# A change to a kernel

A Trainium2 kernel in raw Bass. Each change is traced through the code before it is run; then its result is given, and at the end why.

## The inputs

From the reference program:

~~~python
kernel_name = 'mk_xattn_ffn_d2_seqx_r4_0efcf5'
~~~

The reference program's inputs, by name, type and shape:

~~~text
x: float32 [4, 1024, 256]
ctx_512: float32 [4, 77, 128]
L0_xattn_Wq: float32 [256, 256]
L0_xattn_bq: float32 [256]
L0_xattn_Wk: float32 [128, 256]
L0_xattn_bk: float32 [256]
L0_xattn_Wv: float32 [128, 256]
L0_xattn_bv: float32 [256]
L0_xattn_Wo: float32 [256, 256]
L0_xattn_bo: float32 [256]
L0_ffn_wg: float32 [256, 8]
L0_ffn_w1: float32 [8, 256, 512]
L0_ffn_w3: float32 [8, 256, 512]
L0_ffn_w2: float32 [8, 512, 256]
L1_xattn_Wq: float32 [256, 256]
L1_xattn_Wkv: float32 [512, 128]
L1_xattn_Wo: float32 [256, 256]
L1_ffn_router_W: float32 [256, 15]
L1_ffn_router_b: float32 [15]
L1_ffn_sW1: float32 [256, 256]
L1_ffn_sb1: float32 [256]
L1_ffn_sW2: float32 [256, 256]
L1_ffn_sb2: float32 [256]
L1_ffn_eW1: float32 [15, 256, 256]
L1_ffn_eb1: float32 [15, 256]
L1_ffn_eW2: float32 [15, 256, 256]
L1_ffn_eb2: float32 [15, 256]
~~~

## The kernel

This version passes the check below. Parts that the changes do not touch are left out, as marked.

~~~python
from contextlib import ExitStack
import concourse.bass as bass
from concourse import mybir
ALU = mybir.AluOpType
ACT = mybir.ActivationFunctionType
F32 = mybir.dt.float32
F32R = mybir.dt.float32r
I32 = mybir.dt.int32
BF16 = mybir.dt.bfloat16
AX_X = mybir.AxisListType.X
P = 128
BATCH, SEQ, D = 4, 1024, 256
TOK = BATCH * SEQ
NT = TOK // P
GT = 4
GN = GT * P
NG = TOK // GN
DC = D // P
KV, CTX = 77, 128
H, DH = 16, 16
HC = H // DC
# ... lines 22 to 24 left out
BLK = 256
NBLK = (TOP * TOK + E1 * (BLK - 1)) // BLK
BANK = 512
class Sem:
    def __init__(self, handle):
        self.handle, self.value = handle, 0
    def mark(self, by):
        self.value += by
        return (self, self.value)
class Lane:
    def __init__(self):
        self.steps, self.seen = [], {}
    def wait(self, *marks):
        for m in marks:
            if m is not None and self.seen.get(m[0], 0) < m[1]:
                self.seen[m[0]] = m[1]
                self.steps.append(lambda eng, m=m: eng.wait_ge(m[0].handle, m[1]))
    def do(self, call, sem=None, by=1):
        if sem is None:
            self.steps.append(call)
            return None
        self.steps.append(lambda eng: call(eng).then_inc(sem.handle, by))
        return sem.mark(by)
# ... lines 48 to 50 left out
class Banks:
    def __init__(self, tensors):
        self.tensors, self.free, self.n = tensors, [None] * len(tensors), 0
    def take(self):
        i = self.n % len(self.tensors)
        self.n += 1
        return i, self.tensors[i], self.free[i]
    def release(self, i, mark):
        self.free[i] = mark
def interleave(*streams):
    live = [[g, n] for g, n in streams]
    while live:
        for item in list(live):
            for _ in range(item[1]):
                try:
                    next(item[0])
                except StopIteration:
                    live.remove(item)
                    break
def f(ap):
    return ap.bitcast(F32)
def build(nc, A, out):
    pe, act, dve, pool, sp = (Lane() for _ in range(5))
    ctx = ExitStack()
    names = {}
    def sem(name):
        if name not in names:
            names[name] = Sem(ctx.enter_context(nc.semaphore("s_" + name)))
        return names[name]
    def sb(stack, name, shape, dt=F32):
        return stack.enter_context(nc.sbuf_tensor(name, shape, dt))
    with ctx:
        bank = [ctx.enter_context(nc.psum_tensor(f"bank{i}", [P, BANK], F32)) for i in range(8)]
        x_sb = sb(ctx, "x_sb", [P, NT, D])
        ident = sb(ctx, "ident", [P, P])
        neg_half = sb(ctx, "neg_half", [P, GT])
# ... lines 87 to 89 left out
        acc_d = nc.dram_tensor("acc_scratch", (TOK, D), F32, kind="Internal").ap()
        s_const = sem("const")
        zero = pool.do(lambda e: e.memset(ident[:, :], 0.0), s_const)
        pool.wait(zero)
        pool.do(lambda e: e.affine_select(out=ident[:, :], in_=ident[:, :], compare_op=ALU.not_equal, fill=1.0,
                                          base=0, pattern=[[-1, P]], channel_multiplier=1), s_const)
        const_done = pool.do(lambda e: e.memset(neg_half[:, :], -0.5), s_const)
        x_in = A["x"].rearrange("b (t p) d -> p (b t) d", p=P)
        x_ready = []
        for g in range(NG):
            x_ready.append([sp.do(lambda e, g=g: e.dma_start(x_sb[:, g * GT:(g + 1) * GT, :],
                                                             x_in[:, g * GT:(g + 1) * GT, :]), sem(f"x_io{g}"), 16)])
        def rows(d):
            return d.rearrange("(t p) d -> p t d", p=P)
        def end_phase():
            for lane in (pe, act, dve, pool, sp):
                lane.do(lambda e: e.drain(), phase_end)
            for lane in (pe, act, dve, pool, sp):
                lane.wait((phase_end, phase_end.value))
        def split_weights(stack, name, source, shape, stage, arrived):
            hi, lo = sb(stack, name + "_hi", shape, F32R), sb(stack, name + "_lo", shape, F32R)
            pool.wait(arrived)
            m = pool.do(lambda e: e.tensor_copy(hi[:], stage), sem("weights"))
            pool.wait(m)
            m = pool.do(lambda e: e.tensor_tensor(lo[:], stage, f(hi[:]), ALU.subtract), sem("weights"))
            return hi, lo, m
        def matmul3(o, w_hi, w_lo, x_hi, x_lo, first, last, done=None):
# ... lines 117 to 142 stand in the diff
                i, w, bank_free = banks.take()
                pe.wait(bank_free, src_ready, const_done)
                for j in range(GT):
                    m = pe.do(lambda e, w=w, c=c, j=j: e.transpose(w[:, j * P:(j + 1) * P],
                                                                   src[:, j, c * P:(c + 1) * P], ident[:, :]),
                              sem(what + "_T") if j == GT - 1 else None)
                act.wait(m, *free)
                m = act.do(lambda e, w=w, c=c: e.activation(hi[:, c, :], w[:, :], ACT.Copy), sem(what + "_hi"))
                dve.wait(m, *free)
                m = dve.do(lambda e, w=w, c=c: e.tensor_tensor(lo[:, c, :], w[:, :], f(hi[:, c, :]), ALU.subtract),
                           sem(what + "_lo"))
                banks.release(i, m)
                marks.append(m)
                yield
            return marks[-1]
# ... lines 158 to 166 stand in the diff
                kaug = sb(st, n + "kaug", [P, H, BATCH, KV], F32R)
                kblk = sb(st, n + "kblk", [P, DC, BATCH, HC, KV], F32R)
                vaug = sb(st, n + "vaug", [KV, BATCH, H, DH + 1])
# ... lines 170 to 308 stand in the diff
                                        c == 0, c == DC - 1, sem("attn_q_p"))
                        M["q_p", g] = m
# ... lines 311 to 335 stand in the diff
                                    kblk[:, m_, b, hs, :].rearrange("p h s -> p (h s)"), start=True, stop=True),
                                    sem("attn_max_p"))
                                M["max_p", g] = m
                                h0 = m_ * HC + half * HC // 2
                                dve.wait(m, mark("nmaxT_p", g - 1))
                                m = dve.do(lambda e, w=w, j=j, h0=h0: e.tensor_reduce(
# ... lines 342 to 348 stand in the diff
                    for j in range(GT):
                        m = pe.do(lambda e, w=w, j=j: e.transpose(w[0:H, j * P:(j + 1) * P], nmax[:, j, :],
                                                                 ident[:, :]), sem("attn_nmaxT_p"))
                    M["nmaxT_p", g] = m
                    dve.wait(m, mark("qaug", g - 1))
# ... lines 354 to 435 stand in the diff
            st = ExitStack()
            with st:
                n = "e0_"
                score = sb(st, n + "score", [P, NT, E0])
                slot = sb(st, n + "slot", [P, NT, E0])
                acc_in = []
                with ExitStack() as s2:
                    work = Banks([bank[i] for i in range(3)])
                    xn = sb(s2, n + "xn", [P, NT, D])
                    ln_tmp = (sb(s2, n + "stats", [P, 2, GT, 6]), sb(s2, n + "mv", [P, 2, GT, 2]),
                              sb(s2, n + "rstd", [P, 2, 2, GT]))
                    xT = [sb(s2, n + f"xT{i}", [P, DC, GN]) for i in range(2)]
                    wg = sb(s2, n + "wg", [P, DC, E0])
                    lg = sb(s2, n + "lg", [P, NT, E0])
                    pr = sb(s2, n + "pr", [P, NT, E0])
                    red = sb(s2, n + "red", [P, 3, NT])
                    s_gate = sem(n + "gate")
                    wg_in = sp.do(lambda e: e.dma_start(wg[:], A["L0_ffn_wg"].rearrange("(c p) n -> p c n", p=P)),
                                  sem(n + "wg"), 16)
                    logits = bank[7]
                    xT_used = [None, None]
                    for g in range(NG):
                        ts = slice(g * GT, (g + 1) * GT)
                        sp.wait(*xr[g])
                        acc_in.append(sp.do(lambda e, ts=ts: e.dma_start(rows(acc_d)[:, ts, :], x_sb[:, ts, :]),
                                            sem(f"x_io{g}"), 16))
                        ln = layernorm(g, ln_tmp, xn[:, ts, :], xr[g], [])
                        sp.wait(ln)
                        xn_out = sp.do(lambda e, ts=ts: e.dma_start(rows(xn_d)[:, ts, :], xn[:, ts, :]),
                                       sem("xn_out"), 16)
                        for c in range(DC):
                            i, w, bf = work.take()
                            pe.wait(bf, ln)
                            for j in range(GT):
                                m = pe.do(lambda e, w=w, g=g, c=c, j=j: e.transpose(
                                    w[:, j * P:(j + 1) * P], xn[:, g * GT + j, c * P:(c + 1) * P], ident[:, :]),
                                    sem(n + "xT_p") if j == GT - 1 else None)
                            act.wait(m, xT_used[g % 2])
                            m = act.do(lambda e, w=w, g=g, c=c: e.activation(xT[g % 2][:, c, :], w[:, :], ACT.Copy),
                                       sem(n + "xT"))
                            work.release(i, m)
# ... lines 477 to 492 left out
                    m = act.do(lambda e: e.activation(lg[:], lg[:], ACT.Exp), sem(n + "exp"))
# ... lines 494 to 503 left out
        NCH = P // E0
        CHT = NT // NCH
        CHN = CHT * P
        def select_tokens(s2, n, pr, score, slot, ready):
# ... lines 508 to 517 left out
            before = sb(s2, n + "before", [P, E0, NCH])
# ... lines 519 to 527 left out
            for sgn, base in ((1, 0), (-1, NCH - 1)):
                m = pool.do(lambda e, sgn=sgn, base=base: e.affine_select(
                    out=same[:], in_=same[:], compare_op=ALU.is_ge, fill=0.0, base=base,
                    pattern=[[-sgn * NCH, E0], [0, NCH]], channel_multiplier=sgn), k)
                pool.wait(m)
            m = pool.do(lambda e: e.affine_select(out=before[:], in_=same[:], compare_op=ALU.is_gt, fill=0.0, base=0,
                                                  pattern=[[NCH, E0], [1, NCH]], channel_multiplier=-1), k)
# ... lines 535 to 538 left out
            dve.wait(ready)
# ... lines 540 to 620 left out
        def ffn_blocks(st, n, score, slot, xn_out, acc_in):
# ... lines 622 to 629 left out
            xT = [(sb(st, n + f"xs_hi{i}", [P, DC, GN], F32R), sb(st, n + f"xs_lo{i}", [P, DC, GN], F32R))
# ... lines 631 to 637 left out
            stage = sb(st, n + "stage", [P, sum(cols)])
# ... lines 639 to 653 left out
            def mark(*k):
                return M.get(k)
# ... lines 656 to 668 left out
            def lists(e):
                dve.wait(slots_done, iota_done, mark("list_p", e - 1))
# ... lines 671 to 684 left out
                for s0 in range(0, NT, LT):
                    b = s0 // LT % 2
                    dve.wait(mark("in_row_p", b))
# ... lines 688 to 709 left out
            def gather(i):
                e, half = divmod(i, NBE)
                pool.wait(xn_out, M["ids", e], mark("xs", i - 3))
# ... lines 713 to 719 left out
            def weights(e):
                at = 0
                for k, name in enumerate(("w1", "w3", "w2")):
                    src = A["L0_ffn_" + name][e].rearrange("(c p) n -> p c n", p=P)
                    dst = stage[:, at:at + cols[k]].rearrange("p (c n) -> p c n", c=src.shape[1])
                    sp.wait(mark("w", e - 1, k))
                    arrived = sp.do(lambda q, dst=dst, src=src: q.dma_start(dst, src), sem(n + "stage" + name), 16)
                    hi, lo = (t[:, at:at + cols[k]] for t in wts[e % 2])
                    raw = stage[:, at:at + cols[k]]
                    act.wait(arrived, mark("y_p", (e - 1) * NBE - 1))
                    m = act.do(lambda q, hi=hi, raw=raw: q.activation(hi, raw, ACT.Copy), sem(n + "w_hi"))
                    pool.wait(m)
                    M["w", e, k] = pool.do(lambda q, hi=hi, lo=lo, raw=raw: q.tensor_tensor(lo, raw, f(hi),
                                                                                           ALU.subtract), sem(n + "w"))
# ... lines 734 to 738 left out
            def load(i):
                e, half = divmod(i, NBE)
                dve.wait(M["xg", i], M["weight", e], mark("xT", i - 1))
                for j in range(GT):
                    m = dve.do(lambda q, j=j: q.tensor_scalar(xs[:, j, :], xg[i % 3][:, j, :],
                                                              weight[:, e, half * GT + j:half * GT + j + 1], None,
                                                              ALU.mult), sem(n + "xs"))
                M["xs", i] = m
                m = yield from transpose_split(tb, xs, m, xT[i % 2][0], xT[i % 2][1], [mark("h_p", i - 2)], n + "x")
                M["xT", i] = m
            def hidden(i):
# ... lines 750 to 752 left out
                for m_ in range(HCH):
# ... lines 754 to 756 left out
                    for k, w, bf in ((0, wa, fa), (1, wb, fb)):
                        pe.wait(bf, M["xT", i], M["w", e, k])
# ... lines 759 to 761 left out
                        if k == 0:
                            act.wait(m, mark("h32", i, m_ - 2) if m_ > 1 else mark("h32", i - 1, m_ + HCH - 2))
# ... lines 764 to 767 left out
                    dve.wait(m, ms, mark("h_hi", i, m_ - 2) if m_ > 1 else mark("h_hi", i - 1, m_ + HCH - 2))
                    m = dve.do(lambda q, w=wb, m_=m_: q.tensor_tensor(h32[m_ % 2][:], silu[m_ % 2][:], w[:, :],
                                                                     ALU.mult), sem(n + "h32"))
# ... lines 771 to 781 left out
            def output(i):
                e, half = divmod(i, NBE)
                h_hi, h_lo = hT[i % 2]
                for j in range(GT):
                    iy, w, bf = yb.take()
                    ts = slice(j * P, (j + 1) * P)
# ... lines 788 to 812 left out
            for i in range(NB + 1):
# ... lines 814 to 818 left out
                streams = []
# ... lines 820 to 831 left out
            for g in range(NG):
                ts = slice(g * GT, (g + 1) * GT)
# ... lines 834 to 836 left out
        def experts_relu(xr):
# ... lines 838 to 843 left out
            with st:
# ... lines 845 to 848 left out
                bias = sb(st, n + "bias", [P, 2, D], F32R)
# ... lines 850 to 856 left out
                def mark(*k):
                    return M.get(k)
# ... lines 859 to 862 left out
                              sb(s2, n + "rstd", [P, 2, 2, GT]))
# ... lines 864 to 895 left out
                                      sem(n + "bias"), 16)
# ... lines 897 to 1270 left out
        xr = attention(0, A["L0_xattn_Wq"], A["L0_xattn_Wk"], A["L0_xattn_Wv"], A["L0_xattn_Wo"], A["L0_xattn_bq"],
                       A["L0_xattn_bk"], A["L0_xattn_bv"], A["L0_xattn_bo"], x_ready)
        x_back = []
        experts_swiglu(xr)
        xr = attention(1, A["L1_WqT"], A["L1_WkT"], A["L1_WvT"], A["L1_WoT"], None, None, None, None,
                       x_back)
# ... lines 1277 to 1318 left out
~~~

## The check

Each version is built for the chip and then run in the instruction-level simulator with its race detector on. The run must end, and the outputs must be finite and agree with the reference within bounds. A version can fail by a data race, a semaphore race, a deadlock, NaN or inf, wrong values, a read of memory that it has not written, or a refusal by the build. The simulator fills memory that was never written with NaN and refuses most reads of bytes that still belong to an earlier tile.

## Change 1, to the kernel above

~~~diff
--- before.py
+++ after.py
@@ -117,26 +117,38 @@
             pe.do(lambda e: e.matmul(o, w_hi, x_hi, start=first, stop=False))
             pe.do(lambda e: e.matmul(o, w_lo, x_hi, start=False, stop=False))
             return pe.do(lambda e: e.matmul(o, w_hi, x_lo, start=False, stop=last), done)
-        def layernorm(g, tmp, xn, ready, free):
+        def layernorm_steps(g, tmp, xn, ready, free):
             b = g % 2
             stats, mv, rstd = tmp
             dve.wait(*ready)
             for j in range(GT):
                 m = dve.do(lambda e, j=j: e.bn_stats(stats[:, b, j, :], x_sb[:, g * GT + j, :]), sem("ln_stats"))
+                if j % 2:
+                    yield
             dve.wait(m)
             for j in range(GT):
                 m = dve.do(lambda e, j=j: e.bn_aggr(mv[:, b, j, :], stats[:, b, j, :]), sem("ln_stats"))
             dve.wait(m)
             m = dve.do(lambda e: e.tensor_scalar(rstd[:, b, 0, :], mv[:, b, :, 1], EPS, None, ALU.add), sem("ln_var"))
             pool.wait(m, const_done)
-            m = pool.do(lambda e: e.tensor_tensor(rstd[:, b, 1, :], rstd[:, b, 0, :], neg_half[:, :], ALU.pow),
-                        sem("ln_rstd"))
-            dve.wait(m, *free)
+            rstd_done = pool.do(lambda e: e.tensor_tensor(rstd[:, b, 1, :], rstd[:, b, 0, :], neg_half[:, :], ALU.pow),
+                                sem("ln_rstd"))
+            yield
+            dve.wait(rstd_done, *free)
             for j in range(GT):
                 m = dve.do(lambda e, j=j: e.tensor_scalar(xn[:, j, :], x_sb[:, g * GT + j, :], mv[:, b, j, 0:1],
                                                           rstd[:, b, 1, j:j + 1], ALU.subtract, ALU.mult),
                            sem("ln_out"))
+                if j % 2:
+                    yield
             return m
+        def layernorm(*args):
+            steps = layernorm_steps(*args)
+            while True:
+                try:
+                    next(steps)
+                except StopIteration as end:
+                    return end.value
         def transpose_split(banks, src, src_ready, hi, lo, free, what):
             marks = []
             for c in range(DC):
@@ -158,9 +170,7 @@
         def attention(L, wq_d, wk_d, wv_d, wo_d, bq_d, bk_d, bv_d, bo_d, xr):
             st = ExitStack()
             with st:
-                work = Banks([bank[i] for i in range(4)])
-                smax = Banks([bank[i] for i in range(4, 6)])
-                sexp = Banks([bank[i] for i in range(6, 8)])
+                work, sexp, pv = Banks(bank[0:4]), Banks(bank[4:6]), Banks(bank[6:8])
                 n = f"a{L}_"
                 ln_tmp = (sb(st, n + "stats", [P, 2, GT, 6]), sb(st, n + "mv", [P, 2, GT, 2]),
                           sb(st, n + "rstd", [P, 2, 2, GT]))
@@ -170,139 +180,146 @@
                 qb = sb(st, n + "qb", [P, 4 * DC])
                 wq_hi, wq_lo = sb(st, n + "wq_hi", [P, DC, D], F32R), sb(st, n + "wq_lo", [P, DC, D], F32R)
                 wo_hi, wo_lo = sb(st, n + "wo_hi", [P, DC, D], F32R), sb(st, n + "wo_lo", [P, DC, D], F32R)
-                with ExitStack() as s2:
-                    stage = sb(s2, n + "stage", [P, 2 * DC, D])
-                    wk = sb(s2, n + "wk", [P, D])
-                    wv = sb(s2, n + "wv", [P, D])
-                    ctx_sb = sb(s2, n + "ctx", [KV, BATCH, CTX])
-                    ctxT = sb(s2, n + "ctxT", [P, BATCH, KV])
-                    k_hi = sb(s2, n + "k_hi", [P, DC, BATCH * KV], F32R)
-                    k_lo = sb(s2, n + "k_lo", [P, DC, BATCH * KV], F32R)
-                    pair = sb(s2, n + "pair", [P, 2])
-                    head = sb(s2, n + "head", [P, HC])
-                    bvb = sb(s2, n + "bvb", [KV, D])
-                    def load(dst, src, name):
-                        return sp.do(lambda e: e.dma_start(dst, src), sem("attn_in_" + name), 16)
-                    ctx_in = load(ctx_sb[:], A["ctx_512"].rearrange("b s c -> s b c"), "ctx")
-                    wk_in = load(wk[:], wk_d, "wk")
-                    wv_in = load(wv[:], wv_d, "wv")
-                    wq_in = load(stage[:, 0:DC, :], wq_d.rearrange("(c p) n -> p c n", p=P), "wq")
-                    wo_in = load(stage[:, DC:2 * DC, :], wo_d.rearrange("(c p) n -> p c n", p=P), "wo")
-                    if bq_d is not None:
-                        bq_in = load(qb[:, 0:DC], bq_d, "bq")
-                        bk_in = load(qb[:, DC:2 * DC], bk_d, "bk")
-                        bv_in = load(bvb[:], bv_d.rearrange("(a n) -> a n", a=1).broadcast_to([KV, D]), "bv")
+                stage = sb(st, n + "stage", [P, 2 * DC, D])
+                wk = sb(st, n + "wk", [P, D])
+                wv = sb(st, n + "wv", [P, D])
+                ctx_sb = sb(st, n + "ctx", [KV, BATCH, CTX])
+                ctxT = sb(st, n + "ctxT", [P, BATCH, KV])
+                k_hi = sb(st, n + "k_hi", [P, DC, BATCH * KV], F32R)
+                k_lo = sb(st, n + "k_lo", [P, DC, BATCH * KV], F32R)
+                pair = sb(st, n + "pair", [P, 2])
+                head = sb(st, n + "head", [P, HC])
+                bvb = sb(st, n + "bvb", [KV, D])
+                bob = sb(st, n + "bob", [P, D])
+                def load(dst, src, name):
+                    return sp.do(lambda e: e.dma_start(dst, src), sem("attn_in_" + name), 16)
+                ctx_in = load(ctx_sb[:], A["ctx_512"].rearrange("b s c -> s b c"), "ctx")
+                wk_in = load(wk[:], wk_d, "wk")
+                wv_in = load(wv[:], wv_d, "wv")
+                wq_in = load(stage[:, 0:DC, :], wq_d.rearrange("(c p) n -> p c n", p=P), "wq")
+                wo_in = load(stage[:, DC:2 * DC, :], wo_d.rearrange("(c p) n -> p c n", p=P), "wo")
+                if bq_d is not None:
+                    bq_in = load(qb[:, 0:DC], bq_d, "bq")
+                    bk_in = load(qb[:, DC:2 * DC], bk_d, "bk")
+                    bo_in = load(bob[:], bo_d.rearrange("(a n) -> a n", a=1).broadcast_to([P, D]), "bo")
+                    bv_in = load(bvb[:], bv_d.rearrange("(a n) -> a n", a=1).broadcast_to([KV, D]), "bv")
+                else:
+                    bq_in = bk_in = dve.do(lambda e: e.memset(qb[:], 0.0), sem("attn_bias"))
+                    bv_in = dve.do(lambda e: e.memset(bvb[:], 0.0), sem("attn_bias"))
+                pool.do(lambda e: e.memset(pair[:], 1.0), sem("attn_mask"))
+                m = pool.do(lambda e: e.memset(head[:], 1.0), sem("attn_mask"))
+                pool.wait(m)
+                m = pool.do(lambda e: e.affine_select(out=head[:], in_=head[:], compare_op=ALU.is_ge, fill=0.0,
+                                                      base=0, pattern=[[-DH, HC]], channel_multiplier=1),
+                            sem("attn_mask"))
+                pool.wait(m)
+                m = pool.do(lambda e: e.affine_select(out=head[:], in_=head[:], compare_op=ALU.is_ge, fill=0.0,
+                                                      base=DH - 1, pattern=[[DH, HC]], channel_multiplier=-1),
+                            sem("attn_mask"))
+                head_done = m
+                dve.wait(m)
+                m = dve.do(lambda e: e.tensor_reduce(pair[:], head[:].rearrange("p (a i) -> p i a", i=2),
+                                                     AX_X, ALU.add), sem("attn_mask2"))
+                pair_done = m
+                for part, (hi, lo), arrived in ((0, (wq_hi, wq_lo), wq_in), (1, (wo_hi, wo_lo), wo_in)):
+                    src = stage[:, part * DC:(part + 1) * DC, :]
+                    pool.wait(arrived)
+                    m = pool.do(lambda e, hi=hi, src=src: e.tensor_copy(hi[:], src), sem("attn_w"))
+                    pool.wait(m)
+                    m = pool.do(lambda e, hi=hi, lo=lo, src=src: e.tensor_tensor(lo[:], src, f(hi[:]), ALU.subtract),
+                                sem("attn_w"))
+                    if part == 0:
+                        wq_done = m
                     else:
-                        bq_in = bk_in = dve.do(lambda e: e.memset(qb[:], 0.0), sem("attn_bias"))
-                        bv_in = dve.do(lambda e: e.memset(bvb[:], 0.0), sem("attn_bias"))
-                    pool.do(lambda e: e.memset(pair[:], 1.0), sem("attn_mask"))
-                    m = pool.do(lambda e: e.memset(head[:], 1.0), sem("attn_mask"))
-                    pool.wait(m)
-                    m = pool.do(lambda e: e.affine_select(out=head[:], in_=head[:], compare_op=ALU.is_ge, fill=0.0,
-                                                          base=0, pattern=[[-DH, HC]], channel_multiplier=1),
-                                sem("attn_mask"))
-                    pool.wait(m)
-                    m = pool.do(lambda e: e.affine_select(out=head[:], in_=head[:], compare_op=ALU.is_ge, fill=0.0,
-                                                          base=DH - 1, pattern=[[DH, HC]], channel_multiplier=-1),
-                                sem("attn_mask"))
-                    dve.wait(m)
-                    m = dve.do(lambda e: e.tensor_reduce(pair[:], head[:].rearrange("p (a i) -> p i a", i=2),
-                                                         AX_X, ALU.add), sem("attn_mask2"))
-                    mask_done = m
-                    for part, (hi, lo), arrived in ((0, (wq_hi, wq_lo), wq_in), (1, (wo_hi, wo_lo), wo_in)):
-                        src = stage[:, part * DC:(part + 1) * DC, :]
-                        pool.wait(arrived)
-                        m = pool.do(lambda e, hi=hi, src=src: e.tensor_copy(hi[:], src), sem("attn_w"))
-                        pool.wait(m)
-                        w_done = pool.do(lambda e, hi=hi, lo=lo, src=src: e.tensor_tensor(lo[:], src, f(hi[:]),
-                                                                                         ALU.subtract), sem("attn_w"))
+                        wo_done = m
+                i, w, bf = work.take()
+                pe.wait(bf, ctx_in, const_done)
+                for b in range(BATCH):
+                    m = pe.do(lambda e, b=b, w=w: e.transpose(w[:, b * KV:(b + 1) * KV], ctx_sb[:, b, :],
+                                                              ident[0:KV, 0:KV]), sem("attn_ctxT_p"))
+                act.wait(m)
+                ctxT_done = act.do(lambda e, w=w: e.activation(ctxT[:].rearrange("p b s -> p (b s)"),
+                                                               w[:, 0:BATCH * KV], ACT.Copy), sem("attn_ctxT"))
+                work.release(i, ctxT_done)
+                k_done = []
+                for m_ in range(DC):
                     i, w, bf = work.take()
-                    pe.wait(bf, ctx_in, const_done)
-                    for b in range(BATCH):
-                        m = pe.do(lambda e, b=b, w=w: e.transpose(w[:, b * KV:(b + 1) * KV], ctx_sb[:, b, :],
-                                                                  ident[0:KV, 0:KV]), sem("attn_ctxT_p"))
-                    act.wait(m)
-                    ctxT_done = act.do(lambda e, w=w: e.activation(ctxT[:].rearrange("p b s -> p (b s)"),
-                                                                   w[:, 0:BATCH * KV], ACT.Copy), sem("attn_ctxT"))
-                    work.release(i, ctxT_done)
-                    k_done = []
-                    for m_ in range(DC):
-                        i, w, bf = work.take()
-                        pe.wait(bf, wk_in, ctxT_done)
-                        m = pe.do(lambda e, w=w, m_=m_: e.matmul(w[:, 0:BATCH * KV], wk[:, m_ * P:(m_ + 1) * P],
-                                                                ctxT[:].rearrange("p b s -> p (b s)"),
-                                                                start=True, stop=True), sem("attn_k_p"))
-                        act.wait(m, bk_in)
-                        m = act.do(lambda e, w=w, m_=m_: e.activation(k_hi[:, m_, :], w[:, 0:BATCH * KV], ACT.Identity,
-                                                                     bias=qb[:, DC + m_:DC + m_ + 1]), sem("attn_k_hi"))
-                        dve.wait(m, bk_in)
-                        m = dve.do(lambda e, w=w, m_=m_: e.scalar_tensor_tensor(
-                            out=k_lo[:, m_, :], in0=w[:, 0:BATCH * KV], scalar=qb[:, DC + m_:DC + m_ + 1],
-                            in1=f(k_hi[:, m_, :]), op0=ALU.add, op1=ALU.subtract), sem("attn_k_lo"))
-                        work.release(i, m)
-                        k_done.append(m)
-                    dve.wait(k_done[-1], mask_done)
-                    for m_ in range(DC):
-                        for r in range(4):
-                            q = slice(32 * r, 32 * r + 32)
-                            h0 = m_ * HC + 2 * r
-                            for rows, src in ((0, k_hi), (32, k_lo), (64, k_hi)):
-                                kaug_done = dve.do(lambda e, q=q, h0=h0, rows=rows, src=src, m_=m_: e.tensor_tensor(
-                                    kaug[rows:rows + 32, h0:h0 + 2, :, :].rearrange("p h b s -> p h (b s)"),
-                                    f(src[q, m_, :]).rearrange("p (o s) -> p o s", o=1).broadcast_to([32, 2, BATCH * KV]),
-                                    pair[q, :].rearrange("p (h o) -> p h o", o=1).broadcast_to([32, 2, BATCH * KV]),
-                                    ALU.mult), sem("attn_kaug"))
-                    kaug_done = dve.do(lambda e: e.tensor_copy(
-                        kaug[96:96 + H, :, :, :].rearrange("p h b s -> p h (b s)"),
-                        ident[96:96 + H, 96:96 + H].rearrange("p (h o) -> p h o", o=1).broadcast_to([H, H, BATCH * KV])),
-                        sem("attn_kaug"))
-                    for m_ in range(DC):
-                        for b in range(BATCH):
-                            kblk_done = dve.do(lambda e, m_=m_, b=b: e.tensor_tensor(
-                                kblk[:, m_, b, :, :],
-                                f(k_hi[:, m_, b * KV:(b + 1) * KV]).rearrange("p (o s) -> p o s", o=1)
-                                .broadcast_to([P, HC, KV]),
-                                head[:].rearrange("p (h o) -> p h o", o=1).broadcast_to([P, HC, KV]),
-                                ALU.mult), sem("attn_kblk"))
-                    ones = pool.do(lambda e: e.memset(vaug[:, :, :, DH:DH + 1], 1.0), sem("attn_ones"))
-                    for b in range(BATCH):
-                        i, w, bf = work.take()
-                        pe.wait(bf, wv_in, ctxT_done)
-                        m = pe.do(lambda e, w=w, b=b: e.matmul(w[0:KV, 0:D], ctxT[:, b, :], wv[:, :],
-                                                              start=True, stop=True), sem("attn_v_p"))
-                        dve.wait(m, bv_in)
-                        v_done = dve.do(lambda e, w=w, b=b: e.tensor_tensor(
-                            vaug[:, b, :, 0:DH], w[0:KV, 0:D].rearrange("s (h d) -> s h d", h=H),
-                            bvb[:].rearrange("s (h d) -> s h d", h=H), ALU.add), sem("attn_v"))
-                        work.release(i, v_done)
-                    end_phase()
+                    pe.wait(bf, wk_in, ctxT_done)
+                    m = pe.do(lambda e, w=w, m_=m_: e.matmul(w[:, 0:BATCH * KV], wk[:, m_ * P:(m_ + 1) * P],
+                                                            ctxT[:].rearrange("p b s -> p (b s)"),
+                                                            start=True, stop=True), sem("attn_k_p"))
+                    act.wait(m, bk_in)
+                    m = act.do(lambda e, w=w, m_=m_: e.activation(k_hi[:, m_, :], w[:, 0:BATCH * KV], ACT.Identity,
+                                                                 bias=qb[:, DC + m_:DC + m_ + 1]), sem("attn_k_hi"))
+                    dve.wait(m, bk_in)
+                    m = dve.do(lambda e, w=w, m_=m_: e.scalar_tensor_tensor(
+                        out=k_lo[:, m_, :], in0=w[:, 0:BATCH * KV], scalar=qb[:, DC + m_:DC + m_ + 1],
+                        in1=f(k_hi[:, m_, :]), op0=ALU.add, op1=ALU.subtract), sem("attn_k_lo"))
+                    work.release(i, m)
+                    k_done.append(m)
+                act.wait(head_done, k_done[-1])
+                for m_ in range(DC):
+                    for h in range(HC):
+                        kblk_done = act.do(lambda e, m_=m_, h=h: e.activation(
+                            kblk[:, m_, :, h, :], f(k_hi[:, m_, :]).rearrange("p (b s) -> p b s", b=BATCH), ACT.Copy,
+                            scale=head[:, h:h + 1]), sem("attn_kblk"))
+                dve.wait(k_done[-1], pair_done)
+                act.wait(pair_done)
+                for m_ in range(DC):
+                    for r in range(4):
+                        q = slice(32 * r, 32 * r + 32)
+                        h0 = m_ * HC + 2 * r
+                        kaug_hi = dve.do(lambda e, q=q, h0=h0, m_=m_: e.tensor_tensor(
+                            kaug[0:32, h0:h0 + 2, :, :].rearrange("p h b s -> p h (b s)"),
+                            f(k_hi[q, m_, :]).rearrange("p (o s) -> p o s", o=1).broadcast_to([32, 2, BATCH * KV]),
+                            pair[q, :].rearrange("p (h o) -> p h o", o=1).broadcast_to([32, 2, BATCH * KV]),
+                            ALU.mult), sem("attn_kaug_hi"))
+                        for i in range(2):
+                            kaug_lo = act.do(lambda e, q=q, h=h0 + i, m_=m_, i=i: e.activation(
+                                kaug[32:64, h, :, :].rearrange("p b s -> p (b s)"), f(k_lo[q, m_, :]), ACT.Copy,
+                                scale=pair[q, i:i + 1]), sem("attn_kaug_lo"))
+                kaug_ones = dve.do(lambda e: e.tensor_copy(
+                    kaug[96:96 + H, :, :, :].rearrange("p h b s -> p h (b s)"),
+                    ident[96:96 + H, 96:96 + H].rearrange("p (h o) -> p h o", o=1).broadcast_to([H, H, BATCH * KV])),
+                    sem("attn_kaug_hi"))
+                sp.wait(kaug_hi)
+                kaug_hi2 = sp.do(lambda e: e.dma_start(f(kaug[64:96, :, :, :]), f(kaug[0:32, :, :, :])),
+                                 sem("attn_kaug_hi2"), 16)
+                kaug_done = [kaug_ones, kaug_lo, kaug_hi2]
+                ones = pool.do(lambda e: e.memset(vaug[:, :, :, DH:DH + 1], 1.0), sem("attn_ones"))
+                for b in range(BATCH):
+                    i, w, bf = work.take()
+                    pe.wait(bf, wv_in, ctxT_done)
+                    m = pe.do(lambda e, w=w, b=b: e.matmul(w[0:KV, 0:D], ctxT[:, b, :], wv[:, :],
+                                                          start=True, stop=True), sem("attn_v_p"))
+                    dve.wait(m, bv_in)
+                    v_done = dve.do(lambda e, w=w, b=b: e.tensor_tensor(
+                        vaug[:, b, :, 0:DH], w[0:KV, 0:D].rearrange("s (h d) -> s h d", h=H),
+                        bvb[:].rearrange("s (h d) -> s h d", h=H), ALU.add), sem("attn_v"))
+                    work.release(i, v_done)
                 xn = sb(st, n + "xn", [P, GT, D])
                 xT = sb(st, n + "xT_hi", [P, DC, GN], F32R), sb(st, n + "xT_lo", [P, DC, GN], F32R)
                 q_hi, q_lo = sb(st, n + "q_hi", [P, DC, GN], F32R), sb(st, n + "q_lo", [P, DC, GN], F32R)
                 qaug = [sb(st, n + f"qaug{i}", [P, DC, 4, GN], F32R) for i in range(2)]
                 nmax = sb(st, n + "nmax", [P, GT, H])
                 nmaxT = sb(st, n + "nmaxT", [H, GN], F32R)
-                prob = sb(st, n + "prob", [KV, H, GN])
-                rden = sb(st, n + "rden", [P, 2, H])
+                NR = 8
+                prob = sb(st, n + "prob", [KV, NR, GN])
+                HQ = 4
+                rden = sb(st, n + "rden", [P, 2, GT, HQ])
                 o_sb = sb(st, n + "o", [P, GT, D])
                 oT = sb(st, n + "oT_hi", [P, DC, GN], F32R), sb(st, n + "oT_lo", [P, DC, GN], F32R)
-                bob = None
-                if bo_d is not None:
-                    bob = sb(st, n + "bob", [P, D])
-                    bo_in = sp.do(lambda e: e.dma_start(bob[:], bo_d.rearrange("(a n) -> a n", a=1)
-                                                        .broadcast_to([P, D])), sem("attn_bo"), 16)
                 M = {}
                 def mark(what, g):
                     return M.get((what, g))
-                def front(g):
-                    ln = layernorm(g, ln_tmp, xn, xr[g], [mark("xT", g - 1)])
-                    yield
-                    m = yield from transpose_split(work, xn, ln, xT[0], xT[1], [mark("q_p", g - 1)], "attn_x")
-                    M["xT", g] = m
-                    b = g * GN // SEQ
+                def norm(g):
+                    M["xn", g] = yield from layernorm_steps(g, ln_tmp, xn, xr[g], [mark("xT", g - 1)])
+                def query(g):
+                    M["xT", g] = yield from transpose_split(work, xn, M["xn", g], xT[0], xT[1],
+                                                            [mark("q_p", g - 1)], "attn_x")
                     for m_ in range(DC):
                         i, w, bf = work.take()
-                        pe.wait(bf, M["xT", g], w_done)
+                        pe.wait(bf, M["xT", g], wq_done)
                         for c in range(DC):
                             ws = slice(m_ * P, (m_ + 1) * P)
                             m = matmul3(w[:, :], wq_hi[:, c, ws], wq_lo[:, c, ws], xT[0][:, c, :], xT[1][:, c, :],
@@ -311,25 +328,29 @@
                         act.wait(m, bq_in, mark("qaug", g - 1), mark("max_p", g - 1))
                         m = act.do(lambda e, w=w, m_=m_: e.activation(q_hi[:, m_, :], w[:, :], ACT.Identity,
                                                                      bias=qb[:, m_:m_ + 1]), sem("attn_q_hi"))
-                        dve.wait(m, bq_in, mark("qaug", g - 1))
+                        dve.wait(m, bq_in)
                         m = dve.do(lambda e, w=w, m_=m_: e.scalar_tensor_tensor(
                             out=q_lo[:, m_, :], in0=w[:, :], scalar=qb[:, m_:m_ + 1], in1=f(q_hi[:, m_, :]),
                             op0=ALU.add, op1=ALU.subtract), sem("attn_q_lo"))
                         work.release(i, m)
-                        M["q", g] = m
+                        M["q", g, m_] = m
                         yield
                     dst = qaug[g % 2]
-                    sp.wait(M["q", g], mark("s_p", g - 2))
+                    sp.wait(m, mark("s_p", g - 2))
                     s_q = sem(f"attn_qaug{g % 2}")
                     for r in range(4):
                         for rows, src in ((0, q_hi), (32, q_hi), (64, q_lo)):
                             sp.do(lambda e, dst=dst, r=r, rows=rows, src=src: e.dma_start(
                                 f(dst[rows:rows + 32, :, r, :]), f(src[32 * r:32 * r + 32, :, :])), s_q, 16)
-                    for j in range(GT):
-                        for m_ in range(DC):
+                    yield
+                def maxima(g):
+                    b = g * GN // SEQ
+                    dst = qaug[g % 2]
+                    for m_ in range(DC):
+                        for j in range(GT):
                             for half in range(2):
-                                i, w, bf = smax.take()
-                                pe.wait(bf, M["q", g], kblk_done)
+                                i, w, bf = work.take()
+                                pe.wait(bf, M["q", g, m_], kblk_done)
                                 hs = slice(half * HC // 2, (half + 1) * HC // 2)
                                 m = pe.do(lambda e, w=w, j=j, m_=m_, hs=hs: e.matmul(
                                     w[:, 0:HC // 2 * KV], q_hi[:, m_, j * P:(j + 1) * P],
@@ -342,7 +363,7 @@
                                     nmax[:, j, h0:h0 + HC // 2],
                                     w[:, 0:HC // 2 * KV].rearrange("p (h s) -> p h s", s=KV), AX_X, ALU.max,
                                     negate=True), sem("attn_nmax"))
-                                smax.release(i, m)
+                                work.release(i, m)
                             yield
                     i, w, bf = work.take()
                     pe.wait(bf, m)
@@ -354,82 +375,107 @@
                     m = dve.do(lambda e, w=w: e.tensor_copy(nmaxT[:, :], w[0:H, :]), sem("attn_nmaxT"))
                     work.release(i, m)
                     sp.wait(m)
-                    M["qaug", g] = sp.do(lambda e, dst=dst: e.dma_start(
+                    M["qaug", g] = sp.do(lambda e: e.dma_start(
                         f(dst[96:96 + H, :, :, :]).rearrange("p m r t -> p (m r) t"),
-                        f(nmaxT[:, :]).rearrange("p (o t) -> p o t", o=1).broadcast_to([H, 4 * DC, GN])), s_q, 16)
+                        f(nmaxT[:, :]).rearrange("p (o t) -> p o t", o=1).broadcast_to([H, 4 * DC, GN])),
+                        sem(f"attn_qaug{g % 2}"), 16)
                     yield
-                def scores(g):
+                def score(g, h):
                     b = g * GN // SEQ
-                    for h in range(H):
-                        i, w, bf = sexp.take()
-                        pe.wait(bf, M["qaug", g], kaug_done)
-                        m = pe.do(lambda e, w=w, h=h: e.matmul(w[0:KV, :], kaug[0:96 + H, h, b, :],
-                                                              qaug[g % 2][0:96 + H, h // HC, h % HC // 2, :],
-                                                              start=True, stop=True), sem("attn_s_p"))
-                        M["s_p", g] = m
-                        act.wait(m, mark("pv_p", g - 1))
-                        m = act.do(lambda e, w=w, h=h: e.activation(prob[:, h, :], w[0:KV, :], ACT.Exp,
-                                                                   scale=float(DH) ** -0.5), sem("attn_prob"))
-                        sexp.release(i, m)
-                        M["prob", g] = m
-                        yield
+                    k = g * H + h
+                    i, w, bf = sexp.take()
+                    pe.wait(bf, M["qaug", g], *kaug_done)
+                    m = pe.do(lambda e, w=w: e.matmul(w[0:KV, :], kaug[0:96 + H, h, b, :],
+                                                      qaug[g % 2][0:96 + H, h // HC, h % HC // 2, :],
+                                                      start=True, stop=True), sem("attn_s_p"))
+                    M["s_p", g] = m
+                    act.wait(m, mark("pv_p", k - NR))
+                    m = act.do(lambda e, w=w: e.activation(prob[:, k % NR, :], w[0:KV, :], ACT.Exp,
+                                                           scale=float(DH) ** -0.5), sem("attn_prob"))
+                    sexp.release(i, m)
+                    M["prob", k] = m
+                pv_bank = {}
+                def values(g, h):
+                    b = g * GN // SEQ
+                    k = g * H + h
+                    if h % HQ == 0:
+                        pv_bank[k // HQ] = pv.take()
+                    i, w, bf = pv_bank[k // HQ]
+                    o = w[:, 0:GT * HQ * (DH + 1)].rearrange("p (j h d) -> p j h d", h=HQ, d=DH + 1)
+                    pe.wait(bf, M["prob", k], v_done, ones)
+                    for j in range(GT):
+                        m = pe.do(lambda e, j=j: e.matmul(o[:, j, h % HQ, :], prob[:, k % NR, j * P:(j + 1) * P],
+                                                          vaug[:, b, h, :], start=True, stop=True),
+                                  sem("attn_pv_p") if j == GT - 1 else None)
+                    M["pv_p", k] = m
+                    if h % HQ < HQ - 1:
+                        return
+                    q = h // HQ
+                    dve.wait(m)
+                    m = dve.do(lambda e: e.reciprocal(rden[:, q % 2, :, :], o[:, :, :, DH]), sem("attn_rden"))
+                    dve.wait(m, mark("oT_p", g - 1))
+                    m = dve.do(lambda e: e.tensor_tensor(
+                        o_sb[:, :, q * HQ * DH:(q + 1) * HQ * DH].rearrange("p j (h d) -> p j h d", d=DH),
+                        o[:, :, :, 0:DH],
+                        rden[:, q % 2, :, :].rearrange("p j (h o) -> p j h o", o=1).broadcast_to([P, GT, HQ, DH]),
+                        ALU.mult), sem("attn_o"))
+                    pv.release(i, m)
+                    M["o", g] = m
                 def back(g):
-                    b = g * GN // SEQ
-                    for j in range(GT):
-                        i, w, bf = work.take()
-                        pe.wait(bf, M["prob", g], v_done, ones)
-                        for h in range(H):
-                            m = pe.do(lambda e, w=w, j=j, h=h: e.matmul(
-                                w[:, h * (DH + 1):(h + 1) * (DH + 1)], prob[:, h, j * P:(j + 1) * P],
-                                vaug[:, b, h, :], start=True, stop=True), sem("attn_pv_p") if h == H - 1 else None)
-                        M["pv_p", g] = m
-                        o = w[:, 0:H * (DH + 1)].rearrange("p (h d) -> p h d", d=DH + 1)
-                        dve.wait(m)
-                        m = dve.do(lambda e, o=o, j=j: e.reciprocal(
-                            rden[:, j % 2, :].rearrange("p (h o) -> p h o", o=1), o[:, :, DH:DH + 1]),
-                            sem("attn_rden"))
-                        dve.wait(m, mark("oT_p", g - 1))
-                        m = dve.do(lambda e, o=o, j=j: e.tensor_tensor(
-                            o_sb[:, j, :].rearrange("p (h d) -> p h d", d=DH), o[:, :, 0:DH],
-                            rden[:, j % 2, :].rearrange("p (h o) -> p h o", o=1).broadcast_to([P, H, DH]),
-                            ALU.mult), sem("attn_o"))
-                        work.release(i, m)
-                        M["o", g] = m
-                        yield
                     m = yield from transpose_split(work, o_sb, M["o", g], oT[0], oT[1], [mark("y_p", g - 1)], "attn_o")
                     M["oT_p", g] = m
-                    for j in range(GT):
+                    for j in range(0, GT, 2):
                         i, w, bf = work.take()
-                        pe.wait(bf, M["oT_p", g], w_done)
-                        ts = slice(j * P, (j + 1) * P)
-                        for c in range(DC):
-                            m = matmul3(w[:, 0:D], oT[0][:, c, ts], oT[1][:, c, ts], wo_hi[:, c, :], wo_lo[:, c, :],
-                                        c == 0, c == DC - 1, sem("attn_y_p"))
+                        pe.wait(bf, M["oT_p", g], wo_done)
+                        for o in range(2):
+                            ts = slice((j + o) * P, (j + o + 1) * P)
+                            for c in range(DC):
+                                m = matmul3(w[:, o * D:(o + 1) * D], oT[0][:, c, ts], oT[1][:, c, ts], wo_hi[:, c, :],
+                                            wo_lo[:, c, :], c == 0, c == DC - 1, sem("attn_y_p"))
                         M["y_p", g] = m
-                        xt = x_sb[:, g * GT + j, :]
+                        xt = x_sb[:, g * GT + j:g * GT + j + 2, :]
                         dve.wait(m)
-                        m = dve.do(lambda e, w=w, xt=xt: e.tensor_tensor(xt, w[:, 0:D], xt, ALU.add), sem("attn_x"))
+                        m = dve.do(lambda e, w=w, xt=xt: e.tensor_tensor(
+                            xt, w[:, :].rearrange("p (j d) -> p j d", j=2), xt, ALU.add), sem("attn_x"))
                         work.release(i, m)
-                        if bob is not None:
+                        if bo_d is not None:
                             pool.wait(m, bo_in)
-                            m = pool.do(lambda e, xt=xt: e.tensor_tensor(xt, xt, bob[:], ALU.add), sem("attn_xb"))
+                            m = pool.do(lambda e, xt=xt: e.tensor_tensor(
+                                xt, xt, bob[:].rearrange("p (o d) -> p o d", o=1).broadcast_to([P, 2, D]), ALU.add),
+                                sem("attn_xb"))
                         M["x", g] = m
                         yield
-                interleave((front(0), 1))
+                LAG = 2
+                for stage in (norm(0), query(0), norm(1), maxima(0)):
+                    for _ in stage:
+                        pass
                 for g in range(NG + 1):
-                    streams = []
-                    if g < NG:
-                        streams.append((scores(g), 1))
-                    if g > 0:
-                        streams.insert(0, (back(g - 1), 1))
-                    if g + 1 < NG:
-                        streams.append((front(g + 1), 1))
-                    if g > 0 and g < NG:
-                        bk = back(g - 1)
-                        for _ in range(GT):
-                            next(bk)
-                        streams[0] = (bk, 1)
-                    interleave(*streams)
+                    ahead, top = (query(g + 1), maxima(g + 1)) if g + 1 < NG else ((), ())
+                    ahead, top = iter(ahead), iter(top)
+                    second = norm(g + 2) if g + 2 < NG else iter(())
+                    rest = None
+                    for h in range(H):
+                        if g < NG:
+                            score(g, h)
+                        if h in (0, 1, 2, 3, 4):
+                            next(ahead, None)
+                        if 4 <= h <= 11:
+                            next(top, None)
+                        if h in (12, 13):
+                            next(top, None)
+                        if h in (6, 8, 10, 11, 12, 13):
+                            next(second, None)
+                        k = g * H + h - LAG
+                        if 0 <= k < NG * H:
+                            values(k // H, k % H)
+                        if h == LAG:
+                            rest = back(g - 1) if g > 0 else iter(())
+                        if h in (3, 4, 6, 8):
+                            next(rest, None)
+                    for _ in rest:
+                        pass
+                    for _ in second:
+                        pass
                 end_phase()
             return [[M["x", g]] for g in range(NG)]
         def experts_swiglu(xr):
~~~

### Trace

1. Hunks in order.
 - `layernorm` becomes generator `layernorm_steps` with yields. `rstd_done` names the pool mark, and a wrapper `layernorm` drains the generator. Touches stats, mv, rstd, xn and the sems ln_*.
 - Banks: work 0-3, sexp 4-5, pv 6-7. `smax` is gone.
 - Preparation buffers move from `s2` to `st`, and the `end_phase()` after preparation goes. kblk moves to ACT. The kaug low part moves to ACT, and kaug rows 64:96 come by DMA. `w_done` splits into wq_done and wo_done, and the mask mark into head_done and pair_done.
 - prob becomes an 8-slot ring. rden is [P,2,GT,4], and bob is always allocated.
 - `front` splits into norm, query and maxima. maxima loops m_ outside j and takes work banks. q_lo loses its direct wait on qaug.
 - score, values and back are rewritten, and a hand schedule with LAG = 2 drives them.

2. Generator layernorm. bn_aggr waits the last bn_stats mark, ln_var waits bn_aggr, pool waits ln_var, and `dve.wait(rstd_done, *free)` precedes the output. Other DVE work may fall between the yields, but all the values are locals. stats and mv alternate by g % 2 with DVE as their only user. Pool's new rstd write for g+2 waits a DVE mark later than the reads of g. The wrapper returns `end.value`, so the swiglu caller still gets its mark.

3. Space, per partition in bytes. x_sb 32768, ident 512, neg_half 16, kaug and kblk 19712 each, vaug 4352, ln_tmp 320, qb 32, wq/wo 8192. Stage 4096, wk+wv 2048, ctx 2048, ctxT 1232, k_hi+k_lo 4928, pair+head 40, bvb+bob 2048. xn 4096, xT 8192, q 8192, qaug 32768, nmax 256, nmaxT 2048, prob 16384, rden 128, o 4096, oT 8192. The sum is 186408, against about 208 KiB usable. Lines 87 to 89 are left out, but about 26 KB remains.

4. Does anything lose its only order with the removed `end_phase()`?
 - ident: `const_done` is awaited by PE before the ctx transposes. DVE's read of ident for kaug_ones follows `k_done[-1]`, which descends from those.
 - wq: `pe.wait(bf, M["xT", g], wq_done)`. wo: `wo_done` in back.
 - kblk: `kblk_done` is the last ACT write, and ACT is FIFO. kaug: `*kaug_done` holds kaug_ones, kaug_lo and kaug_hi2. kaug_ones is the ninth DVE increment and so covers the eight hi writes.
 - vaug: `v_done, ones`. qb: `bq_in` on ACT and DVE. bob: `bo_in` on Pool.
 - Banks carry over through `work`, whose releases persist. Nothing is left open.

5. kaug contents. `head[p,h]` is 1 for p//16 == h; `pair[p,i]` is 1 for (p//16)%2 == i. For r=1, m_=0, q is 32:64 and h0=2. DVE writes kaug[0:32, 2:4], and ACT writes kaug[32:64, 2+i] with `scale=pair[q, i:i+1]`. ACT waited pair_done and k_done. SP waits kaug_hi (value 8 in layer 0), then copies rows 0:32 to 64:96, which matches the query rows q_hi, q_hi, q_lo. Rows 96:112 are the identity. All 112 contracted rows are written.
 The DVE multiply's two SBUF inputs start in the same quadrant. ACT takes per-partition scale operands on whichever function's table is read. The Trainium skill (ScalarE activation tables) says bias and scale work as immediates or per-partition SBUF pointers whatever table is read, though it mentions special operand handling for Copy. That leaves a small doubt over Copy with a pointer scale.

6. kblk on ACT: out `kblk[:, m_, :, h, :]` is [128,4,77], in is k_hi viewed [128,4,77], scale head[:,h]. The 16 instructions fill all heads and batches. Values equal the old product.

7. Late binding: lambdas in loops. `h=h0 + i`, `m_=m_`, `q=q` are defaults. score and values are plain calls, so k, b, h, o are per call. `for stage in (...)` rebinds stage, but load() and `src=` used it eagerly. `for o in range(2)` passes slices to matmul3 as arguments. No lambda sees a wrong value.

8. Schedule of query and maxima, iteration g. query(g+1) has five yields, at h=0..4: two transposes, q m_=0 at h=2 (where M["xT"] is set), q m_=1 at h=3, DMAs at h=4. maxima(g+1) starts at h=4 after that, so `M["q", g, m_]` exists. Its eight yields fall at h=4..11, and the nmaxT part with the last DMA at h=12, provided omitted lines 342 to 348 hold no yield; the replaced lines show them to be a tail of one short step. A step more is covered by h=13.
 In the next iteration `mark("qaug", g-1)` and `mark("max_p", g-1)` are therefore set. Startup: norm(0), query(0), norm(1), maxima(0); norm(1) finds xT 0.
 norm(g+2) starts at h=6, where `mark("xT", g+1)` already exists, and is drained at the end of the iteration.

9. Removed wait on q_lo: may DVE overwrite q_lo while DMAs of g-1 read it? `dve.wait(m)` waits the ACT q_hi write, and ACT itself waited `mark("qaug", g-1)`. That mark counts 13 DMAs (208) on one semaphore, so a full count means all landed. It closes by transitivity. The semaphore's next use, g+2, comes after `sp.wait(m, mark("s_p", g-2))`, and score had waited the count first. No foreign increment can satisfy it.

10. prob ring. score k writes slot k%8 after `mark("pv_p", k - NR)`. values runs 2 behind, so k-8 is already traced. For k=8, h=8: pv_p 0 was set at h=2. At g=8, h=0,1 give k=126,127, the last two. prob k is awaited through M["prob", k].

11. pv banks. Group 0 takes bank 6, group 1 bank 7, group 2 waits group 0's release, the DVE multiply. Each bank holds 4*4*17 = 272 floats. Every matmul is a complete single group; start=True clears bits, not data, so earlier columns survive. PE and DVE never share the bank at once: DVE waits the last matmul, PE the release.

12. o_sb reuse. values(g,3) runs at h=5. back(g-1) is advanced at h=3 (c=0), h=4 (c=1), and `M["oT_p", g] = m` runs only at h=6. So at h=5 `mark("oT_p", g-1)` is None. Can DVE overwrite o_sb columns 0:64 while PE transposes them? Both chunk transposes were queued on PE at h=3 and h=4, ahead of the values(g,3) matmuls at h=5. DVE waits those matmuls by `dve.wait(m)` before the reciprocal. The Trainium skill's TensorE page states that matmuls start and complete in program order, and a transpose is a matmul. The overwrite therefore follows the reads. From h=9 the mark is present.
 back(g-1) starts at h=3, after values(g-1,15) at h=1 has set M["o", g-1].

13. back. Two 256-column outputs share one bank. The o=0 sum finishes before o=1's start clears bits, so no open group is lost. `mark("y_p", g-1)` exists since the former back was exhausted. x_sb of g is read only by norm(g), long done on DVE. Pool's bias add waits the DVE mark.

14. Operands of the new DVE multiply: [128,4,4,16], three free dimensions, one PSUM input. rden broadcasts with step 0. The layout fits three free dimensions. rden halves are reused by DVE alone, with RAW covered by `dve.wait(m, ...)`.

15. Deadlock: every wait uses a mark already made in trace order, and each lane keeps that order, so the trace order is a valid execution. Work banks are released before each yield, so no stale free mark is taken. Each compute semaphore has one incrementing engine.

16. Weighing. No fault was found. The riskiest access is the o_sb overwrite with the absent oT_p mark, closed by `dve.wait(m)` on PE matmuls queued after the transposes. The remaining doubts are the detector's view of that order and ACT.Copy with a pointer scale. The forecast is a pass.

Verdict before the run: it passes the check (chance of passing: 82 in 100).

### Result

The version passed the check.

## Why change 1 passed

A near version failed with a data race:

~~~text
RaceCondition: Single-core race (core 0)
READ(a0_k_hi) without proper synchronization with prior op WRITE(a0_k_hi) which is Activation instruction #2, but this READ is only synchronized with Activation instructions through #1.
Prior Instruction I-2202 : ACT Activation wait:S[s_attn_in_bk]>=16 out=[dt.float32r@a0_k_hi_set:[[616, 128], [1, 308]]] in=[dt.float32@bank1_set:[[512, 128], [1, 308]], dt.float32@a0_qb_set+2:[[8, 128], [1, 1]], 1, 0] func=ActivationFunctionType.Identity  update:S[s_attn_k_hi]++1
[cut]
~~~

From that version to this one:

~~~diff
--- before.py
+++ after.py
@@ -258,5 +258,5 @@
                     work.release(i, m)
                     k_done.append(m)
-                act.wait(head_done)
+                act.wait(head_done, k_done[-1])
                 for m_ in range(DC):
                     for h in range(HC):
@@ -265,5 +265,5 @@
                             scale=head[:, h:h + 1]), sem("attn_kblk"))
                 dve.wait(k_done[-1], pair_done)
-                act.wait(k_done[-1], pair_done)
+                act.wait(pair_done)
                 for m_ in range(DC):
                     for r in range(4):
~~~

The easiest place to break is the kblk build, which this change moves from DVE to ACT. ACT writes `k_hi[:, m_, :]` and soon afterwards reads `f(k_hi[:, m_, :])` itself, so queue order alone would have to carry a read after write.

`act.wait(head_done, k_done[-1])` closes it. `k_done[-1]` is the second `attn_k_lo` mark. Each k_lo instruction on DVE first waits for the ACT mark of its own k_hi write, so both writes have completed. The later k_lo reads for `kaug_lo` are covered by the same wait.

The near version had only `act.wait(head_done)` there, with `k_done[-1]` placed after the kblk loop. Its message names I-2202, ACT instruction #2, writing k_hi from bank1 with qb bias column 2, which is the m_ = 0 write. The reader was synchronized only through #1. That is likely the ctxT copy, reached through `pe.wait(bf, wk_in, ctxT_done)`. The reader is likely the first kblk activation, since the message does not name it.

The deciding rule behind the message: on ACT, a read of what the same engine wrote needs a semaphore path from the write or an explicit drain in between. The Trainium skill's VectorE page reports stale same-engine reads, including a ScalarE accumulator output used as the next scale. In the replaced code kblk was built on DVE behind `dve.wait(k_done[-1], mask_done)`.

On a chip. No chip run of this version is shown, and a pass in the simulator leaves that open.

The trace in hindsight. The forecast was right, but no step closed the k_hi read on ACT. Step 6 checked only shapes and values. Step 4 took `kblk_done` for later readers, and step 5 noted the k_done wait for kaug only.

Step 8: "omitted lines 342 to 348" is false; they are printed in the diff, and the tail has one yield, after the last DMA.

Step 13: "x_sb of g is read only by norm(g)" is false; the `attn_x` add and the Pool bias add read it too, ordered by `dve.wait(m)` and `pool.wait(m, bo_in)`.

Step 15: "Each compute semaphore has one incrementing engine" is false; five lanes increment `phase_end`.

The pass settles, for the simulator, step 12's PE order for o_sb and the Copy with a pointer scale. The byte total recounts to 186408.

To carry over. When a consumer moves onto the engine that produces its input, check that a completion mark reaching the last producing write is awaited before the first read, not merely before a later loop.
